# A change to a kernel

A Trainium2 kernel in Tile. Each change is traced through the code before it is run; then its result is given, and at the end why.

## The inputs

From the reference program:

~~~python
kernel_name = 'mk_seq_postln_d2_jaxref_r4_8a5948'
~~~

The reference program's inputs, by name, type and shape:

~~~text
L0_attn_x: float32 [4, 1024, 256]
L0_attn_Wq: float32 [256, 256]
L0_attn_Wk: float32 [256, 256]
L0_attn_Wv: float32 [256, 512]
L0_attn_Wg: float32 [256, 512]
L0_attn_Wgk1: float32 [256, 16]
L0_attn_Wgk2: float32 [16, 256]
L0_attn_bgk2: float32 [256]
L0_attn_Wo: float32 [512, 256]
L0_attn_rms_w: float32 [128]
L0_ffn_ln_gamma: float32 [256]
L0_ffn_ln_beta: float32 [256]
L0_ffn_router_w: float32 [8, 256]
L0_ffn_gate_up_w: float32 [8, 1536, 256]
L0_ffn_down_w: float32 [8, 256, 768]
L0_ffn_shared_gate_up_w: float32 [512, 256]
L0_ffn_shared_down_w: float32 [256, 256]
L1_attn_Wq: float32 [512, 256]
L1_attn_bq: float32 [512]
L1_attn_Wk: float32 [512, 256]
L1_attn_bk: float32 [512]
L1_attn_Wv: float32 [256, 256]
L1_attn_bv: float32 [256]
L1_attn_Wo: float32 [256, 256]
L1_attn_bo: float32 [256]
L1_attn_head_norm_w: float32 [16, 16]
L1_attn_lq1: float32 [16, 16]
L1_attn_lk1: float32 [16, 16]
L1_attn_lq2: float32 [16, 16]
L1_attn_lk2: float32 [16, 16]
L1_ffn_Wr: float32 [256, 8]
L1_ffn_Wi: float32 [8, 256, 256]
L1_ffn_Wo: float32 [8, 256, 256]
~~~

## The kernel

This version passes the check below. Parts that the changes do not touch are left out, as marked.

~~~python
from contextlib import ExitStack
from itertools import zip_longest
import numpy as np
import concourse.bass as bass
import concourse.tile as tile
from concourse import mybir
from concourse.bass import ts
from concourse.masks import make_causal_mask, make_identity
from concourse._compat import with_exitstack
F32 = mybir.dt.float32
AF = mybir.ActivationFunctionType
ALU = mybir.AluOpType
AX = mybir.AxisListType
PSUM = bass.MemoryType.PSUM
P = 128
D = 256
DC = D // P
S = 1024
NT = S // P
E = 8
GH, GV, CH = 4, 512, 64
# ... lines 22 to 24 left out
AH, HD = 16, 16
LAMBDA_INIT = 0.2
SL = 32
VW = HD + 1
class Ctx:
    def __init__(self, tc, const, xres):
        self.tc, self.nc = tc, tc.nc
        self.const, self.xres = const, xres
# ... lines 33 to 42 left out
def layernorm(c, pool, out, src, eps=1e-5):
    nc = c.nc
    st = pool.tile([P, 6], F32, tag="ln_st", name="ln_st")
# ... lines 46 to 50 left out
def bc(ap, axis, n):
    a = ap.unsqueeze(axis)
    shape = list(a.shape)
    shape[axis] = n
    return a.to_broadcast(shape)
def top2(c, pool, logits, n):
    nc = c.nc
    def new(shape, name):
        return pool.tile(shape, F32, tag=name, name=name)
# ... lines 60 to 70 left out
    def first(src, k):
# ... lines 72 to 75 left out
        rk = new([P, n, E], f"t_rk{k}")
# ... lines 77 to 87 left out
def layer0_attention(c, B, x, xT, wq, wk, wv, wg, wgk1, wgk2a, wo, rms_w, router):
    tc, nc, ident = c.tc, c.nc, c.ident
    NG = 4
    GT = NG * P
    with ExitStack() as es:
        wp = es.enter_context(tc.tile_pool(name="a0_w", bufs=1))
        io = es.enter_context(tc.tile_pool(name="a0_io", bufs=2))
        gp = es.enter_context(tc.tile_pool(name="a0_g", bufs=2))
        sp = es.enter_context(tc.tile_pool(name="a0_s", bufs=2))
        st = es.enter_context(tc.tile_pool(name="a0_st", bufs=4))
        ps = es.enter_context(tc.tile_pool(name="a0_ps", bufs=2, space=PSUM))
        ps1 = es.enter_context(tc.tile_pool(name="a0_ps1", bufs=1, space=PSUM))
# ... lines 100 to 109 left out
        wv_s = weight(wv, GV, "wv_s")
        wo_s = wp.tile([P, GH, D], F32)
# ... lines 112 to 148 left out
        for grp in range(B * S // GT):
# ... lines 150 to 189 left out
            for pr in range(2):
                bp = ps1.tile([P, NG, P], F32, tag="bp", name="bp")
# ... lines 192 to 207 left out
                rp = ps1.tile([P, 2, D], F32, tag="bp", name="rp")
# ... lines 209 to 217 left out
            for tt in range(NG):
                vp = ps.tile([P, GV], F32, tag="proj", name="vp")
                rows(vp, wv_s, 0, GV, tt)
                nc.scalar.copy(v[:, tt, :], vp)
            for tt in range(NG):
# ... lines 223 to 236 left out
                before = []
                for ch in range(2):
# ... lines 239 to 245 left out
                    last = tt * P + ch * CH + CH - 1
# ... lines 247 to 270 left out
                sq = sp.tile([P, GH, P], F32, bufs=1)
                nc.scalar.activation(sq, op.rearrange("p (h f) -> p h f", h=GH), AF.Square)
                ss = st.tile([P, GH], F32)
# ... lines 274 to 281 left out
                tp = ps1.tile([P, GH, P], F32, tag="tp", name="tp")
# ... lines 283 to 286 left out
                yp = ps1.tile([P, D], F32, tag="tp", name="yp")
# ... lines 288 to 293 left out
        for _ in ahead:
            pass
def transposed(c, ps, tag, src):
    tp = ps.tile([P, DC, P], F32, tag=tag, name="tp")
    for d in range(DC):
        c.nc.tensor.transpose(tp[:, d, :], src[:, ts(d, P)], c.ident)
    return tp
class Router:
    def __init__(self, c, es, B, gamma, beta, rwT, sguT, sdT):
        tc, nc = c.tc, c.nc
        T = B * S
        TT = T // P
        U32 = mybir.dt.uint32
        kp = es.enter_context(tc.tile_pool(name="r0_k", bufs=1))
        st = es.enter_context(tc.tile_pool(name="r0_st", bufs=4))
        self.es2 = ExitStack()
        wp = self.es2.enter_context(tc.tile_pool(name="r0_w", bufs=1, side="right"))
        sp = self.es2.enter_context(tc.tile_pool(name="r0_s", bufs=1, side="right"))
# ... lines 312 to 332 left out
        at = wp.tile([P, 2, TT], F32)
# ... lines 334 to 337 left out
        def shared(b, h, pg, pu, py):
# ... lines 339 to 349 left out
            for i in range(HB // P):
                acc = c.xres[b * NT + h * (HB // P) + i]
                yp = py[0].tile([P, D], F32, tag=py[1], name="yp")
# ... lines 353 to 355 left out
        def route(b, py, pg, pu):
            lg = sp.tile([P, NT, E], F32, tag="lgs", name="lgs")
            xns = []
            for i in range(NT):
                h, k = divmod(i, HB // P)
# ... lines 361 to 364 left out
                xns.append(xn)
                layernorm(c, st, xn, c.xres[b * NT + i])
                yield
                tp = transposed(c, py[0], py[1], xn)
                for d in range(DC):
                    nc.vector.tensor_scalar(
                        nT[:, d, ts(k, P)], tp[:, d, :], gb[:, 0, d : d + 1], gb[:, 1, d : d + 1],
                        ALU.mult, ALU.add,
                    )
                yield
                lp = py[0].tile([P, E], F32, tag=py[1], name="lg")
                mm(nc, lp, [(nT[:, d, ts(k, P)], rw[:, d, :]) for d in range(DC)])
                nc.scalar.copy(lg[:, i, :], lp)
                yield
                if k == HB // P - 1 and b < B - 2:
                    yield from shared(b, h, pg, pu, py)
            _, oh1, oh2, v1, v2 = top2(c, sp, lg, NT)
            yield
            bs = ts(b, NT)
            nc.vector.tensor_copy(ohs[:, 0, bs, :], oh1)
            nc.vector.tensor_copy(ohs[:, 1, bs, :], oh2)
            d2 = sp.tile([P, NT], F32)
            nc.vector.tensor_tensor(d2, v2, v1, ALU.subtract)
            nc.scalar.activation(d2, d2, AF.Exp)
            g1 = sp.tile([P, NT], F32)
            nc.vector.tensor_scalar(g1, d2, 1.0, None, ALU.add)
            nc.vector.reciprocal(gates[:, 0, bs], g1)
            nc.vector.tensor_tensor(gates[:, 1, bs], d2, gates[:, 0, bs], ALU.mult)
            oh = sp.tile([P, NT, E], F32)
            nc.vector.tensor_tensor(oh, oh1, oh2, ALU.add)
# ... lines 395 to 397 left out
            for i in range(b * NT, b * NT + NT):
                nc.vector.tensor_tensor(free[:, i + 1, :], nt[:, 1, i - b * NT, :], free[:, i, :], ALU.add)
            row = sp.tile([P, NT, E], F32)
            nc.vector.tensor_tensor(row, nt[:, 0], free[:, bs, :], ALU.add)
            for k, o in enumerate((oh1, oh2)):
                r = sp.tile([P, NT, E], F32, tag=f"r{k}", name=f"r{k}")
                nc.vector.tensor_tensor(r, row, o, ALU.mult)
                nc.vector.tensor_reduce(at[:, k, bs], r, AX.X, ALU.add)
            ri = sp.tile([P, 2, NT], U32)
            nc.vector.tensor_copy(ri, at[:, :, bs])
            for i in range(NT):
                for k in range(2):
                    s = nc.gpsimd.indirect_dma_start(
                        rows, bass.IndirectOffsetOnAxis(ap=ri[:, k, i : i + 1], axis=0), xns[i], None
                    )
                    for o in sent:
                        tc.declare_no_dep(s.ins, o.ins, reason="no two tokens have the same row")
                    sent.append(s)
                yield
        self.kp, self.st, self.gb = kp, st, gb
        self.ohs, self.gates, self.at, self.free, self.iEW = ohs, gates, at, free, iEW
        self.route, self.shared = route, shared
def layer0_ffn(c, es0, B, r, wpk):
    tc, nc = c.tc, c.nc
    T = B * S
    TT = T // P
    RB = 256
    NB = 2 * T // RB + E - 1
    NJ = RB // P
    U32 = mybir.dt.uint32
    W1 = DC * 2 * FF
    st0 = r.st
    yp0 = es0.enter_context(tc.tile_pool(name="f0_yt", bufs=3, reuse_waits="tile"))
    ohs, gates, at, free, iEW, gb, rows = r.ohs, r.gates, r.at, r.free, r.iEW, r.gb, r.rows
    with ExitStack() as es:
        wp = es.enter_context(tc.tile_pool(name="f0_w", bufs=1, reuse_waits="tile"))
        ep = es.enter_context(tc.tile_pool(name="f0_e", bufs=2, reuse_waits="tile"))
        sp = es.enter_context(tc.tile_pool(name="f0_s", bufs=3, reuse_waits="tile"))
        pt = es.enter_context(tc.tile_pool(name="f0_pt", bufs=2, space=PSUM, reuse_waits="tile"))
        pg = es.enter_context(tc.tile_pool(name="f0_pg", bufs=2, space=PSUM, reuse_waits="tile"))
        pu = es.enter_context(tc.tile_pool(name="f0_pu", bufs=2, space=PSUM, reuse_waits="tile"))
        py = es.enter_context(tc.tile_pool(name="f0_py", bufs=2, space=PSUM, reuse_waits="tile"))
        outs = tc.dram_tile([NB * RB, D], F32, name="f0_outs")
        def count(shape, pattern, base, mult):
            k = wp.tile(shape, F32, name=f"n{len(consts)}", tag=f"n{len(consts)}")
            nc.gpsimd.iota(k, pattern=pattern, base=base, channel_multiplier=mult, allow_small_or_imprecise_dtypes=True)
            consts.append(k)
# ... lines 445 to 452 left out
        rest = (
            step for b in range(B - 2, B) for h in range(2) for step in r.shared(b, h, ps[1], ps[2], ps[0])
        )
        for k, _ in enumerate(r.route(B - 1, *ps)):
            if k > 3 * NT and k % 2:
                next(rest, None)
# ... lines 459 to 462 left out
        first = wp.tile([P, E + 1], F32)
        nc.vector.memset(first, 0.0)
        nb = wp.tile([P, E], F32)
        nc.vector.tensor_reduce(nb, more, AX.X, ALU.add)
        for e in range(E):
            nc.vector.tensor_tensor(first[:, e + 1 : e + 2], first[:, e : e + 1], nb[:, e : e + 1], ALU.add)
        of = wp.tile([P, NB, E], F32)
        lt = wp.tile([P, NB, E], F32)
        nc.vector.tensor_tensor(of, bc(iNB, 2, E), bc(first[:, 0:E], 1, NB), ALU.is_ge)
        nc.vector.tensor_tensor(lt, bc(iNB, 2, E), bc(first[:, 1 : E + 1], 1, NB), ALU.is_lt)
        nc.vector.tensor_tensor(of, of, lt, ALU.mult)
        def pick(v, name):
            nc.vector.tensor_tensor(lt, of, bc(v, 1, NB), ALU.mult)
            r = wp.tile([P, NB], F32, tag=name, name=name)
            nc.vector.tensor_reduce(r, lt, AX.X, ALU.add)
# ... lines 478 to 480 left out
        nc.vector.tensor_scalar(ex, ex, float(P), iP, ALU.mult, ALU.add)
        nc.vector.tensor_copy(wi, ex)
        off = wp.tile([P, E], F32)
        nc.vector.scalar_tensor_tensor(off, first[:, 0:E], -float(RB), iEW, ALU.mult, ALU.add)
        end = wp.tile([P, E], F32)
        nc.vector.tensor_scalar(end, free[:, TT, :], -1.0, None, ALU.add)
        start = pick(off, "start")
        nc.vector.scalar_tensor_tensor(start, iNB, float(RB), start, ALU.mult, ALU.add)
        last = pick(end, "last")
        xf = wp.tile([P, NB, NJ], F32)
        nc.vector.tensor_tensor(xf, bc(start, 2, NJ), bc(iJ, 1, NB), ALU.add)
        nc.vector.tensor_tensor(xf, xf, bc(last, 2, NJ), ALU.min)
        xi = wp.tile([P, NB, NJ], U32)
        nc.vector.tensor_copy(xi, xf)
        for _ in rest:
            pass
# ... lines 497 to 500 left out
        nc.vector.tensor_reduce(less, of2, AX.X, ALU.add)
        nc.vector.tensor_tensor(less, at, less, ALU.subtract)
        yi = r.kp.tile([P, 2, TT], U32, name="yi", tag="yi")
        nc.vector.tensor_copy(yi, less)
        def rows_of(i):
            w = ep.tile([P, W1 + NF * D], F32, tag="w", name="w")
            nc.gpsimd.indirect_dma_start(w, None, wpk, bass.IndirectOffsetOnAxis(ap=wi[:, i : i + 1], axis=0))
            tp = pt.tile([P, DC, NJ, P], F32, tag="t", name="tx")
            for j in range(NJ):
                x = sp.tile([P, D], F32, tag="xg", name="xg", bufs=4)
                nc.gpsimd.indirect_dma_start(
                    x, None, rows, bass.IndirectOffsetOnAxis(ap=xi[:, i, j : j + 1], axis=0)
                )
                for d in range(DC):
                    nc.tensor.transpose(tp[:, d, j, :], x[:, ts(d, P)], c.ident)
            nT = sp.tile([P, DC, RB], F32, tag="nTb", name="nTb", bufs=2)
            for d in range(DC):
                nc.vector.tensor_scalar(
                    nT[:, d, :], tp[:, d].rearrange("p j q -> p (j q)"), gb[:, 0, d : d + 1],
                    gb[:, 1, d : d + 1], ALU.mult, ALU.add,
# ... lines 521 to 523 left out
        for i in range(NB):
            w1, w2, nT = ahead
            hT = sp.tile([P, NF, RB], F32, tag="hT", name="hT", bufs=2)
            for f in range(0, NF, 2):
                gps = pg.tile([P, 2, RB], F32, tag="g", name="gpb")
                ups = pu.tile([P, 2, RB], F32, tag="u", name="upb")
                for k in range(2):
                    mm(nc, gps[:, k, :], [(w1[:, d, ts(f + k, P)], nT[:, d, :]) for d in range(DC)])
                for k in range(2):
                    mm(nc, ups[:, k, :], [(w1[:, d, ts(NF + f + k, P)], nT[:, d, :]) for d in range(DC)])
                sg = sp.tile([P, 2, RB], F32, tag="sg", name="sgb")
                nc.scalar.activation(sg, gps, AF.Silu)
                nc.vector.tensor_tensor(hT[:, f : f + 2, :], ups, sg, ALU.mult)
            if i + 1 < NB:
                ahead = rows_of(i + 1)
            yp = py.tile([P, NJ, D], F32, tag="y", name="ypb")
            for j in range(NJ):
                mm(nc, yp[:, j, :], [(hT[:, f, ts(j, P)], w2[:, f, :]) for f in range(NF)])
# ... lines 542 to 571 stand in the diff
        nc.sync.dma_start(wv_s, wvT.rearrange("(c p) f -> p c f", p=P))
        wo_s = wp.tile([P, DC, D], F32)
        nc.sync.dma_start(wo_s, woT.rearrange("(c p) f -> p c f", p=P))
        hw = wp.tile([P, DC], F32)
        nc.sync.dma_start(hw, hnw.rearrange("(c p) -> p c", p=P), allow_slow_non_contiguous=True)
        for d in range(DC):
            nc.vector.tensor_scalar(
                wo_s[:, d, :], wo_s[:, d, :], hw[:, d : d + 1], 1.0 - LAMBDA_INIT, ALU.mult, ALU.mult
            )
        bqk_b = wp.tile([P, 2, 512], F32)
        nc.sync.dma_start(bqk_b, bqk.partition_broadcast(P))
        bv_b = wp.tile([P, D], F32)
        nc.sync.dma_start(bv_b, bv.partition_broadcast(P))
        bo_b = wp.tile([P, D], F32)
        nc.sync.dma_start(bo_b, bo.partition_broadcast(P))
        tr = wp.tile([P, NT, 2, 3, 8], F32)
        nc.sync.dma_start(tr, trig.rearrange("(t p) u k f -> p t u k f", p=P))
        lam = wp.tile([P, AH, 2], F32)
        nc.vector.memset(lam, 1.0)
        ls = wp.tile([P, 2, AH], F32)
        with tc.tile_pool(name="a1_l", bufs=1, reuse_waits="tile") as lpool:
            lq = lpool.tile([P, 4, AH, HD], F32)
            nc.sync.dma_start(lq, lqk.partition_broadcast(P))
            lp = lpool.tile([P, 2, AH, HD], F32)
            nc.vector.tensor_tensor(lp[:, 0], lq[:, 0], lq[:, 1], ALU.mult)
            nc.vector.tensor_tensor(lp[:, 1], lq[:, 2], lq[:, 3], ALU.mult)
            nc.vector.tensor_reduce(ls, lp, AX.X, ALU.add)
        nc.scalar.activation(ls, ls, AF.Exp)
        ld = wp.tile([P, AH], F32)
        nc.vector.tensor_tensor(ld, ls[:, 1, :], ls[:, 0, :], ALU.subtract)
        nc.vector.tensor_scalar(lam[:, :, 1], ld, LAMBDA_INIT, None, ALU.subtract)
        BF = mybir.dt.bfloat16
        maskneg = wp.tile([P, 4, P], BF)
        ident16 = wp.tile([P, P], BF)
        with tc.tile_pool(name="a1_k", bufs=1, reuse_waits="tile") as kp:
            mask32 = kp.tile([P, P], F32)
# ... lines 608 to 617 stand in the diff
            nc.gpsimd.memset(w, 0.0)
            nc.gpsimd.memset(w[:, 1, :, HD : HD + 1], 1.0)
            qks.append(w)
        for i in range(2):
            va = wp.tile([P, NT, UH * VW + SL - VW], F32, tag=f"va{i}", name=f"va{i}")
            nc.gpsimd.memset(va, 1.0)
            vas.append(va)
# ... lines 625 to 666 stand in the diff
                for h in range(2):
                    turner.tensor_tensor(
                        r2[:, :, :, h, :], qk[:, :, :, 1 - h, :], bc(tr[:, i, :, 1 + h, :], 2, NS), ALU.mult
# ... lines 670 to 759 stand in the diff
                for j, q0 in parts:
                    if j >= qc * NQ:
                        nc.gpsimd.affine_select(
                            out=e[:, :, at : at + P], in_=e[:, :, at : at + P],
                            pattern=[[0, 2], [1, P]], compare_op=ALU.is_ge, fill=0.0,
# ... lines 765 to 785 stand in the diff
                rl = st.tile([P, NQ, 4], F32, tag="rl", name="rl")
                nc.vector.reciprocal(rl, tp[:, :, :, HD])
                h0 = hh * UH + 2 * g
                nc.vector.tensor_tensor(
                    rl, rl, bc(lam[:, h0 : h0 + 2, :].rearrange("p h k -> p (h k)"), 1, NQ), ALU.mult
                )
                on = sp.tile([P, NQ, 4, HD], F32, tag="on", name="on")
# ... lines 793 to 878 stand in the diff
    with ExitStack() as es:
        wp = es.enter_context(tc.tile_pool(name="f1_w", bufs=1, reuse_waits="tile"))
        lp = es.enter_context(tc.tile_pool(name="f1_l", bufs=2, reuse_waits="tile"))
        sp = es.enter_context(tc.tile_pool(name="f1_s", bufs=3, reuse_waits="tile"))
        st = es.enter_context(tc.tile_pool(name="f1_st", bufs=4, reuse_waits="tile"))
        pt = es.enter_context(tc.tile_pool(name="f1_pt", bufs=2, space=PSUM, reuse_waits="tile"))
        pl = es.enter_context(tc.tile_pool(name="f1_pl", bufs=1, space=PSUM, reuse_waits="tile"))
        py = es.enter_context(tc.tile_pool(name="f1_py", bufs=5, space=PSUM, reuse_waits="tile"))
        rw = wp.tile([P, DC, E], F32)
        nc.sync.dma_start(rw, wr.rearrange("(c p) e -> p c e", p=P))
        ws = [wp.tile([P, DC, EC, D], F32, tag=f"w{i}", name=f"w{i}") for i in range(E // EC)]
        for e in range(E):
            a = lp.tile([P, DC, D], F32, tag="wi", name="wi")
            nc.sync.dma_start(a, wiT[e].rearrange("(c p) f -> p c f", p=P))
            b = lp.tile([P, DC, D], F32, tag="wo", name="wo")
            nc.sync.dma_start(b, wo[e].rearrange("(c p) f -> p c f", p=P))
            wps = py.tile([P, DC, D], F32, tag="yp", name="wps")
            for d in range(DC):
                mm(nc, wps[:, d, :], [(a[:, h, ts(d, P)], b[:, h, :]) for h in range(DC)])
            nc.scalar.copy(ws[e // EC][:, :, e % EC, :], wps)
        xTs = [wp.tile([P, DC, P], F32, tag=f"xT{t}", name=f"xT{t}") for t in range(B * NT)]
        combs = []
        def route(b):
            lg = pl.tile([P, NT, E], F32, tag="lg", name="lg")
            for i in range(NT):
                t = b * NT + i
                tp = transposed(c, pt, "tp", c.xres[t])
                nc.scalar.copy(xTs[t], tp)
                mm(nc, lg[:, i, :], [(xTs[t][:, d, :], rw[:, d, :]) for d in range(DC)])
                yield
            pr, oh1, oh2, _, _ = top2(c, sp, lg, NT)
            oh = sp.tile([P, NT, E], F32)
            nc.vector.tensor_tensor(oh, oh1, oh2, ALU.add)
            comb = wp.tile([P, NT, E], F32, tag=f"comb{b}", name=f"comb{b}")
            nc.vector.tensor_tensor(comb, pr, oh, ALU.mult)
            combs.append(comb)
        def mix(t):
            acc, comb = c.xres[t], combs[t // NT]
            for j in range(E // EC):
                yp = py.tile([P, EC, D], F32, tag="yp", name="yp")
                mm(nc, yp, [(xTs[t][:, d, :], ws[j][:, d]) for d in range(DC)])
                for k in range(EC):
                    e = j * EC + k
                    nc.vector.scalar_tensor_tensor(
                        acc, yp[:, k, :], comb[:, t % NT, e : e + 1], acc, ALU.mult, ALU.add
                    )
            y = sp.tile([P, D], F32)
            layernorm(c, st, y, acc)
            nc.sync.dma_start(out[ts(t, P), :], y)
        for _ in route(0):
            pass
        for b in range(B):
            ahead = route(b + 1) if b + 1 < B else iter(())
            for i in range(NT):
                mix(b * NT + i)
                next(ahead, None)
            for _ in ahead:
                pass
@with_exitstack
def kernel_body(ctx, tc, a, out, phases=(0, 1, 2, 3)):
    nc = tc.nc
    T = a["x"].shape[0]
    B = T // S
    const = ctx.enter_context(tc.tile_pool(name="const", bufs=1))
    xpool = ctx.enter_context(tc.tile_pool(name="xres", bufs=1))
    xres = [xpool.tile([P, D], F32, tag=f"x{t}", name=f"x{t}") for t in range(T // P)]
    c = Ctx(tc, const, xres)
    c.ident = const.tile([P, P], F32, name="ident", tag="ident")
    make_identity(nc, c.ident)
    c.neghalf = const.tile([P, 1], F32, name="neghalf", tag="neghalf")
    nc.vector.memset(c.neghalf, -0.5)
    c.rev = const.tile([P, E], F32, name="rev", tag="rev")
    for e in range(E):
        nc.vector.memset(c.rev[:, e : e + 1], float(E - e))
    router = Router(c, ctx, B, a["m_gamma"], a["m_beta"], a["m_rwT"], a["m_sguT"], a["m_sdT"])
    if 0 in phases:
        layer0_attention(
            c, B, a["x"], a["xT"], a["g_wq"], a["g_wk"], a["g_wv"], a["g_wg"], a["g_wgk1"], a["g_wgk2"],
            a["g_wo"], a["g_rms"], router,
        )
# ... lines 959 to 972 stand in the diff
        for t in range(T // P):
            nc.sync.dma_start(out[ts(t, P), :], xres[t])
def rope_table():
    half = HD // 2
    inv = (np.float32(1.0) / np.float32(10000.0) ** (np.arange(half, dtype=np.float32) / np.float32(half)))
    ang = np.arange(S, dtype=np.float32)[:, None] * inv.astype(np.float32)[None, :]
    cos, sin = np.cos(ang), np.sin(ang)
    k = np.stack([cos, -sin, sin], axis=1)
    return np.ascontiguousarray(np.stack([k * np.float32(HD**-0.5), k], axis=1).astype(np.float32))
def experts(gu, dn):
    gu = gu.reshape(E, DC, P, 2 * FF).transpose(0, 2, 1, 3).reshape(E * P, -1)
    dn = dn.reshape(E, NF, P, D).transpose(0, 2, 1, 3).reshape(E * P, -1)
    return np.concatenate([gu, dn], axis=1)
def layouts(i):
    def t(w):
        return np.swapaxes(np.asarray(w), -1, -2)
    x = np.asarray(i["L0_attn_x"]).reshape(-1, D)
    wq, wk = np.asarray(i["L1_attn_Wq"]), np.asarray(i["L1_attn_Wk"])
    bq, bk = np.asarray(i["L1_attn_bq"]), np.asarray(i["L1_attn_bk"])
    wqk = np.concatenate([wq.reshape(2, 256, D), wk.reshape(2, 256, D)], axis=1)
    bqk = np.concatenate([bq.reshape(2, 256), bk.reshape(2, 256)], axis=1)
    got = {
        "x": x,
        "xT": t(x),
# ... lines 997 to 1010 left out
        "d_wqkT": wqk.transpose(2, 0, 1),
        "d_bqk": bqk,
        "d_wvT": t(i["L1_attn_Wv"]),
        "d_bv": i["L1_attn_bv"],
        "d_woT": t(i["L1_attn_Wo"]),
        "d_bo": i["L1_attn_bo"],
        "d_hnw": np.asarray(i["L1_attn_head_norm_w"]).reshape(-1),
        "d_lqk": np.stack([np.asarray(i[f"L1_attn_{n}"]) for n in ("lq1", "lk1", "lq2", "lk2")]),
        "d_trig": rope_table(),
# ... lines 1020 to 1023 left out
    return {n: np.ascontiguousarray(np.asarray(v)) for n, v in got.items()}
def build(arrays, phases=(0, 1, 2, 3)):
    import concourse.bacc as bacc
    nc = bacc.Bacc("TRN2", target_bir_lowering=False, num_devices=1)
    aps = {
        n: nc.dram_tensor(f"in_{n}", v.shape, mybir.dt.from_np(v.dtype), kind="ExternalInput").ap()
        for n, v in arrays.items()
    }
    out = nc.dram_tensor("out_x", arrays["x"].shape, F32, kind="ExternalOutput").ap()
# ... lines 1033 to 1035 left out
def kernel(**inputs):
    from concourse.bass_utils import run_bass_kernel_spmd
    arrays = layouts(inputs)
    nc = build(arrays)
    r = run_bass_kernel_spmd(nc, [{f"in_{n}": v for n, v in arrays.items()}], core_ids=[0])
    return r.results[0]["out_x"].reshape(np.asarray(inputs["L0_attn_x"]).shape)
~~~

## The check

Each version is built for the chip and then run in the instruction-level simulator with its race detector on. The run must end, and the outputs must be finite and agree with the reference within bounds. A version can fail by a data race, a semaphore race, a deadlock, NaN or inf, wrong values, a read of memory that it has not written, or a refusal by the build. The simulator fills memory that was never written with NaN and refuses most reads of bytes that still belong to an earlier tile. Tile gives a tile its slot at its first write; tiles of one tag take their slots in the order in which the code first writes them, while other ready work may be reordered; a deadlock over slots is found when the kernel is built.

## Change 1, to the kernel above

~~~diff
--- before.py
+++ after.py
@@ -542,30 +542,34 @@
             y = sp.tile([P, NJ, D], F32, tag="yb", name="yb")
             nc.scalar.copy(y, yp)
             nc.sync.dma_start(outs[ts(i, RB), :].rearrange("(j p) d -> p j d", p=P), y)
-    def combine(t):
+    def combine(t, after=None):
         acc = c.xres[t]
         for k in range(2):
             y = yp0.tile([P, D], F32, tag="yt", name="yt")
-            nc.gpsimd.indirect_dma_start(
+            f = nc.gpsimd.indirect_dma_start(
                 y, None, outs, bass.IndirectOffsetOnAxis(ap=yi[:, k, t : t + 1], axis=0)
             )
+            if after is not None:
+                tc.add_manual_dep(
+                    f.ins, after.ins.name, mybir.DependencyInfo(mybir.DependencyClass.NoSync, mybir.DependencyReason.DATA),
+                    reason="not before it is wanted",
+                )
             nc.vector.scalar_tensor_tensor(acc, y, gates[:, k, t : t + 1], acc, ALU.mult, ALU.add)
         layernorm(c, st0, acc, acc)
     return combine
-def layer1_attention(c, B, wqkT, bqk, wvT, bv, woT, bo, hnw, lqk, trig, combine):
-    tc, nc, ident = c.tc, c.nc, c.ident
+class Layer1Attention:
     UH = AH // 2
     NG = UH // 2
     NS = 2 * UH
     QC = 512
     NQ = QC // P
-    LAG = 1
-    BIG = 3.0e38
-    with ExitStack() as es:
+    STEPS = 20
+    LAG = STEPS + 2
+    def __init__(self, c, es, wqkT, bqk, wvT, bv, woT, bo, hnw, lqk, trig):
+        tc, nc, ident = c.tc, c.nc, c.ident
+        UH, NS = self.UH, self.NS
+        BIG = 3.0e38
         wp = es.enter_context(tc.tile_pool(name="a1_w", bufs=1, reuse_waits="tile"))
-        pp = es.enter_context(tc.tile_pool(name="a1_p", bufs=3, space=PSUM, reuse_waits="tile"))
-        po = es.enter_context(tc.tile_pool(name="a1_o", bufs=1, space=PSUM, reuse_waits="tile"))
-        pm = es.enter_context(tc.tile_pool(name="a1_m", bufs=1, space=PSUM, reuse_waits="tile"))
         wqk_s = wp.tile([P, DC, 2, 512], F32)
         nc.sync.dma_start(wqk_s, wqkT.rearrange("(c p) u f -> p c u f", p=P))
         wv_s = wp.tile([P, DC, D], F32)
@@ -608,10 +612,6 @@
             make_causal_mask(nc, mask32, mask_val=-1e30)
             nc.vector.tensor_copy(maskneg, bc(mask32, 1, 4))
             nc.vector.tensor_copy(ident16, ident)
-        bp = es.enter_context(tc.tile_pool(name="a1_b", bufs=2, reuse_waits="tile"))
-        sp = es.enter_context(tc.tile_pool(name="a1_s", bufs=2, reuse_waits="tile"))
-        ee = es.enter_context(tc.tile_pool(name="a1_e", bufs=4, reuse_waits="tile"))
-        st = es.enter_context(tc.tile_pool(name="a1_st", bufs=4, reuse_waits="tile"))
         qks, vas, tops = [], [], []
         for i in range(2):
             w = wp.tile([P, 2, NS, SL], F32, tag=f"qks{i}", name=f"qks{i}")
@@ -625,42 +625,57 @@
             top = wp.tile([P, 4, NT, 8], F32, tag=f"top{i}", name=f"top{i}")
             nc.gpsimd.memset(top, BIG)
             tops.append(top)
-        turn = 0
+        self.wqk_s, self.wv_s, self.wo_s, self.bqk_b, self.bv_b, self.bo_b = wqk_s, wv_s, wo_s, bqk_b, bv_b, bo_b
+        self.tr, self.lam, self.maskneg, self.ident16 = tr, lam, maskneg, ident16
+        self.qks, self.vas, self.tops = qks, vas, tops
+    def run(self, c, B, combine):
+        tc = c.tc
+        with ExitStack() as es:
+            self.pp = es.enter_context(tc.tile_pool(name="a1_p", bufs=3, space=PSUM, reuse_waits="tile"))
+            self.po = es.enter_context(tc.tile_pool(name="a1_o", bufs=1, space=PSUM, reuse_waits="tile"))
+            self.pm = es.enter_context(tc.tile_pool(name="a1_m", bufs=1, space=PSUM, reuse_waits="tile"))
+            self.bp = es.enter_context(tc.tile_pool(name="a1_b", bufs=2, reuse_waits="tile"))
+            self.sp = es.enter_context(tc.tile_pool(name="a1_s", bufs=2, reuse_waits="tile"))
+            self.ee = es.enter_context(tc.tile_pool(name="a1_e", bufs=4, reuse_waits="tile"))
+            self.st = es.enter_context(tc.tile_pool(name="a1_st", bufs=4, reuse_waits="tile"))
+            for i in range(NT):
+                combine(i)
+            with tc.manual_schedule(engines={mybir.EngineType.PE}):
+                self.steps(c, B, combine)
+    def steps(self, c, B, combine):
+        tc, nc, ident = c.tc, c.nc, c.ident
+        UH, NG, NS, QC, NQ = self.UH, self.NG, self.NS, self.QC, self.NQ
+        pp, po, pm, bp, sp, ee, st = self.pp, self.po, self.pm, self.bp, self.sp, self.ee, self.st
+        wqk_s, wv_s, wo_s, bqk_b, bv_b, bo_b = self.wqk_s, self.wv_s, self.wo_s, self.bqk_b, self.bv_b, self.bo_b
+        tr, lam, maskneg, ident16 = self.tr, self.lam, self.maskneg, self.ident16
         xTs, o, kTs, qTs = {}, {}, {}, {}
         def work(u, name):
             if u == 0:
                 return pp.tile([P, 2, QC], F32, tag="sc", name=name)[:, 0, :]
             return pm.tile([P, QC], F32, tag="m", name=name)
-        def load_x(b, i):
-            if i == 0:
-                xTs[b] = bp.tile([P, DC, S], F32, tag="xT", name="xT", bufs=1)
-            tp = work(2 * b, "tp")[:, 0:D].rearrange("p (d q) -> p d q", d=DC)
-            for d in range(DC):
-                nc.tensor.transpose(tp[:, d, :], c.xres[b * NT + i][:, ts(d, P)], ident)
-            nc.scalar.copy(xTs[b][:, :, ts(i, P)], tp)
-        def to_slots(u, out, src):
-            tp = work(u, "tps").rearrange("p (g q) -> p g q", g=NG)
-            for g in range(NG):
-                nc.tensor.transpose(tp[:, g, :], src[:, 4 * g : 4 * g + 4, :], ident)
-            nc.scalar.copy(out, tp)
         def prepare(u):
-            nonlocal turn
             b, hh = divmod(u, 2)
             kT = kTs[u] = bp.tile([P, NG, S], F32, tag="kT", name="kT")
             qT = qTs[u] = bp.tile([P, NG, S], F32, tag="qT", name="qT")
-            va = vas[u % 2]
-            for i in range(NT):
-                if hh == 0:
-                    load_x(b, i)
-                    yield
-                elif b + 1 < B:
-                    combine(b * NT + NT + i)
-                xT = xTs[b]
-                w = qks[turn]
-                turn = (turn + 1) % 2
+            va = self.vas[u % 2]
+            if hh == 0:
+                xTs[b] = bp.tile([P, DC, S], F32, tag="xT", name="xT", bufs=1)
+            xT = xTs[b]
+            def inputs(tp, i):
+                v = tp.rearrange("p (d q) -> p d q", d=DC)
+                for d in range(DC):
+                    nc.tensor.transpose(v[:, d, :], c.xres[b * NT + i][:, ts(d, P)], ident)
+                nc.scalar.copy(xT[:, :, ts(i, P)], v)
+            def to_slots(out, src):
+                tp = work(u, "tps").rearrange("p (g q) -> p g q", g=NG)
+                for g in range(NG):
+                    nc.tensor.transpose(tp[:, g, :], src[:, 4 * g : 4 * g + 4, :], ident)
+                nc.scalar.copy(out, tp)
+            def turn(i):
+                w = self.qks[i % 2]
                 qkp = work(u, "qkp")
                 mm(nc, qkp, [(xT[:, d, ts(i, P)], wqk_s[:, d, hh, :]) for d in range(DC)])
-                qk = sp.tile([P, 2, NS, 2, 8], F32)
+                qk = sp.tile([P, 2, NS, 2, 8], F32, tag="qk", name="qk")
                 nc.vector.tensor_tensor(qk.rearrange("p u s h f -> p (u s h f)"), qkp, bqk_b[:, hh, :], ALU.add)
                 turner = nc.vector if u == 0 else nc.gpsimd
                 r2 = sp.tile([P, 2, NS, 2, 8], F32, tag="rot2", name="rot2")
@@ -670,90 +685,118 @@
                     )
                 v = qk.rearrange("p u s h f -> p u (s h) f")
                 turner.tensor_tensor(v, v, bc(tr[:, i, :, 0, :], 2, 2 * NS), ALU.mult)
-                turner.tensor_tensor(
+                last = turner.tensor_tensor(
                     w.rearrange("p u s w -> p (u s) w")[:, :, 0:HD],
                     qk.rearrange("p u s h f -> p (u s) (h f)"),
                     r2.rearrange("p u s h f -> p (u s) (h f)"), ALU.add,
                 )
-                yield
-                vp = work(u, "vp")[:, 0 : UH * HD].rearrange("p (h f) -> p h f", f=HD)
+                if hh == 1 and b + 1 < B:
+                    combine(b * NT + NT + i, last)
+            def values(i):
+                m = work(u, "vp")
+                vp = m[:, 0 : UH * HD].rearrange("p (h f) -> p h f", f=HD)
                 mm(nc, vp, [(xT[:, d, ts(i, P)], wv_s[:, d, ts(hh, P)]) for d in range(DC)])
                 nc.vector.tensor_tensor(
                     va[:, i, 0 : UH * VW].rearrange("p (h w) -> p h w", w=VW)[:, :, 0:HD], vp,
                     bv_b[:, ts(hh, P)].rearrange("p (h w) -> p h w", w=HD), ALU.add,
                 )
+                if hh == 0 and i + 1 < NT:
+                    inputs(m[:, UH * HD : UH * HD + D], i + 1)
+            if hh == 0:
+                inputs(work(u, "tp")[:, 0:D], 0)
                 yield
-                to_slots(u, kT[:, :, ts(i, P)], w[:, 1])
-                yield
-                to_slots(u, qT[:, :, ts(i, P)], w[:, 0])
-                yield
+            for i in range(NT + 1):
+                if i < NT:
+                    turn(i)
+                    yield
+                if i:
+                    to_slots(kT[:, :, ts(i - 1, P)], self.qks[(i - 1) % 2][:, 1])
+                    yield
+                if i < NT:
+                    values(i)
+                    yield
+                if i:
+                    to_slots(qT[:, :, ts(i - 1, P)], self.qks[(i - 1) % 2][:, 0])
+                    yield
         banks = [([(i, i, i + 1) for i in range(4)], (slice(0, 4), slice(7, 8)), True)]
         banks += [([(i, i, i + 1) for i in range(4, 8)], (slice(4, 8), slice(7, 8)), True)]
         banks += [([(i, 0, 4)], (slice(i, i + 1), slice(0, 4)), False) for i in range(4, 8)]
         banks += [([(2, 0, 2), (6, 4, 6)], (slice(2, 7, 4), slice(4, 6)), False)]
         banks += [([(3, 0, 2), (7, 4, 6)], (slice(3, 8, 4), slice(4, 6)), False)]
         banks += [([(i, i - 1, i) for i in (1, 3, 5, 7)], (slice(1, 8, 2), slice(6, 7)), False)]
-        def maxima(n):
+        def maxima(n, t):
             u, g = divmod(n, NG)
-            kT, qT, top = kTs[u], qTs[u], tops[n % 2]
-            for parts, (ri, rk), diag in banks:
-                for pair in range(2):
-                    sc = pp.tile([P, 2, QC], F32, tag="sc", name="sc")
-                    if diag:
-                        for half in range(2):
-                            nc.tensor.matmul(
-                                sc[:, half, :], lhsT=ident16, rhs=maskneg.rearrange("p b k -> p (b k)"),
-                                start=True, stop=False,
-                            )
-                    at = 0
-                    for n, (i, k0, k1) in enumerate(parts):
-                        w = (k1 - k0) * P
-                        for half in range(2):
-                            s = 2 * pair + half
-                            sl = slice(SL * s, SL * s + SL)
-                            nc.tensor.matmul(
-                                sc[:, half, at : at + w], lhsT=qT[sl, g, ts(i, P)],
-                                rhs=kT[sl, g, k0 * P : k1 * P], start=not diag,
-                                stop=not diag or n == len(parts) - 1,
-                            )
-                        at += w
-                    out = top[:, 2 * pair : 2 * pair + 2, ri, rk]
-                    nc.vector.tensor_reduce(
-                        out, sc.rearrange("p h (a b k) -> p h a b k", a=out.shape[2], k=P), AX.X, ALU.max,
-                        negate=True,
+            kT, qT, top = kTs[u], qTs[u], self.tops[n % 2]
+            k, pair = divmod(t, 2)
+            parts, (ri, rk), diag = banks[k]
+            sc = pp.tile([P, 2, QC], F32, tag="sc", name="sc")
+            todo = []
+            if diag:
+                for half in range(2):
+                    nc.tensor.matmul(
+                        sc[:, half, :], lhsT=ident16, rhs=maskneg.rearrange("p b k -> p (b k)"),
+                        start=True, stop=False,
                     )
-                    yield
+            at = 0
+            for k, (i, k0, k1) in enumerate(parts):
+                w = (k1 - k0) * P
+                for half in range(2):
+                    s = 2 * pair + half
+                    sl = slice(SL * s, SL * s + SL)
+                    todo.append(
+                        (sc[:, half, at : at + w], qT[sl, g, ts(i, P)], kT[sl, g, k0 * P : k1 * P],
+                         not diag, not diag or k == len(parts) - 1)
+                    )
+                at += w
+            def after():
+                out = top[:, 2 * pair : 2 * pair + 2, ri, rk]
+                nc.vector.tensor_reduce(
+                    out, sc.rearrange("p h (a b k) -> p h a b k", a=out.shape[2], k=P), AX.X, ALU.max,
+                    negate=True,
+                )
+            return todo, after
+        def least(n):
+            u, g = divmod(n, NG)
             nm = st.tile([P, 4, NT], F32, tag="nm", name="nm")
-            nc.vector.tensor_reduce(nm, top, AX.X, ALU.min)
-            tp = pm.tile([4 * NT, P], F32, tag="m", name="tpm")
-            nc.tensor.transpose(tp, nm.rearrange("p s i -> p (s i)"), ident)
-            nmT = st.tile([4 * NT, P], F32, tag="nmT", name="nmT")
-            nc.vector.tensor_copy(nmT, tp)
-            for s in range(4):
-                r = SL * s + HD
-                nc.sync.dma_start(
-                    qT[r : r + 1, g, :].rearrange("o (i q) -> o i q", q=P), nmT[NT * s : NT * s + NT, :]
-                )
-            yield
-        def attend(n):
+            nc.vector.tensor_reduce(nm, self.tops[n % 2], AX.X, ALU.min)
+            def job():
+                tp = pm.tile([4 * NT, P], F32, tag="m", name="tpm")
+                nc.tensor.transpose(tp, nm.rearrange("p s i -> p (s i)"), ident)
+                nmT = st.tile([4 * NT, P], F32, tag="nmT", name="nmT")
+                nc.vector.tensor_copy(nmT, tp)
+                for s in range(4):
+                    r = SL * s + HD
+                    nc.sync.dma_start(
+                        qTs[u][r : r + 1, g, :].rearrange("o (i q) -> o i q", q=P), nmT[NT * s : NT * s + NT, :]
+                    )
+            return job
+        items = []
+        for qc in range(S // QC):
+            d0 = qc * NQ
+            of = [[(j, 0)] for j in range(d0 + 1)] + [[(d0 + 1, P), (d0 + 3, 3 * P)], [(d0 + 2, 2 * P)]]
+            items += [(qc, parts, k == 0, k == len(of) - 1) for k, parts in enumerate(of)]
+        assert 2 * len(items) == self.STEPS and 2 * len(banks) == self.STEPS - 2
+        es_, oas = {}, {}
+        def numerators(n, t):
             u, g = divmod(n, NG)
-            b, hh = divmod(u, 2)
-            kT, qT, va = kTs[u], qTs[u], vas[u % 2]
-            if hh == 0 and g == 0:
-                o[b] = bp.tile([P, NT, AH, HD], F32, tag="o", name="o", bufs=2)
-            def numerators(qc, parts, pair):
-                w = sum(QC - q0 for _, q0 in parts)
-                sc = pp.tile([P, 2, QC], F32, tag="sc", name="sa")
-                at = 0
-                for j, q0 in parts:
-                    for half in range(2):
-                        s = 2 * pair + half
-                        sl = slice(SL * s, SL * s + SL)
-                        nc.tensor.matmul(
-                            sc[:, half, at : at + QC - q0], lhsT=kT[sl, g, ts(j, P)],
-                            rhs=qT[sl, g, qc * QC + q0 : (qc + 1) * QC], start=True, stop=True,
-                        )
-                    at += QC - q0
+            kT, qT = kTs[u], qTs[u]
+            k, other = divmod(t, 2)
+            pair = 1 - other
+            qc, parts, _, _ = items[k]
+            w = sum(QC - q0 for _, q0 in parts)
+            sc = pp.tile([P, 2, QC], F32, tag="sc", name="sa")
+            todo = []
+            at = 0
+            for j, q0 in parts:
+                for half in range(2):
+                    s = 2 * pair + half
+                    sl = slice(SL * s, SL * s + SL)
+                    todo.append(
+                        (sc[:, half, at : at + QC - q0], kT[sl, g, ts(j, P)],
+                         qT[sl, g, qc * QC + q0 : (qc + 1) * QC], True, True)
+                    )
+                at += QC - q0
+            def after():
                 e = ee.tile([P, 2, QC], F32, tag="e", name="e")
                 nc.scalar.activation(e[:, :, 0:w], sc[:, :, 0:w], AF.Exp)
                 at = 0
@@ -765,21 +808,33 @@
                             base=0, channel_multiplier=-1,
                         )
                     at += QC - q0
-                return e
-            def values(oa, es_, qc, parts):
-                at = 0
-                for j, q0 in parts:
-                    for s in range(4):
-                        h = 2 * g + s // 2
-                        nc.tensor.matmul(
-                            oa[SL * s : SL * s + SL, q0:QC],
-                            lhsT=va[:, j, h * VW : h * VW + SL], rhs=es_[s // 2][:, s % 2, at : at + QC - q0],
-                            start=j == 0, stop=j == qc * NQ + 2,
-                        )
-                    at += QC - q0
-            def combine(oa, qc):
-                ot = sp.tile([P, QC], F32, tag="ot", name="ot")
-                nc.scalar.copy(ot, oa)
+                es_[pair] = e
+            return todo, after
+        def values_of(n, k):
+            u, g = divmod(n, NG)
+            b, hh = divmod(u, 2)
+            va = self.vas[u % 2]
+            qc, parts, first, last = items[k]
+            if first:
+                oas[0] = po.tile([P, QC], F32, tag="oa", name="oa")
+            if hh == 0 and g == 0 and k == 0:
+                o[b] = bp.tile([P, NT, AH, HD], F32, tag="o", name="o", bufs=2)
+            oa, ob = oas[0], o[b]
+            at = 0
+            for p, (j, q0) in enumerate(parts):
+                for s in range(4):
+                    h = 2 * g + s // 2
+                    nc.tensor.matmul(
+                        oa[SL * s : SL * s + SL, q0:QC],
+                        lhsT=va[:, j, h * VW : h * VW + SL], rhs=es_[s // 2][:, s % 2, at : at + QC - q0],
+                        start=first and p == 0, stop=last and p == len(parts) - 1,
+                    )
+                at += QC - q0
+            if not last:
+                return None
+            ot = sp.tile([P, QC], F32, tag="ot", name="ot")
+            nc.scalar.copy(ot, oa)
+            def job():
                 tp = pm.tile([P, NQ, 4, SL], F32, tag="m", name="tpo")
                 for i in range(NQ):
                     nc.tensor.transpose(tp[:, i, :, :], ot[:, ts(i, P)], ident)
@@ -793,86 +848,84 @@
                 nc.vector.tensor_tensor(on, tp[:, :, :, 0:HD], bc(rl, 3, HD), ALU.mult)
                 ov = on.rearrange("p q (h k) f -> p q h k f", k=2)
                 nc.gpsimd.tensor_tensor(
-                    o[b][:, qc * NQ : (qc + 1) * NQ, h0 : h0 + 2, :], ov[:, :, :, 0, :], ov[:, :, :, 1, :], ALU.add
+                    ob[:, qc * NQ : (qc + 1) * NQ, h0 : h0 + 2, :], ov[:, :, :, 0, :], ov[:, :, :, 1, :], ALU.add
                 )
-            late = []
-            def finish():
-                oa, done, qc, parts, last = late.pop(0)
-                values(oa, done, qc, parts)
-                if last:
-                    combine(oa, qc)
-            for qc in range(S // QC):
-                d0 = qc * NQ
-                items = [[(j, 0)] for j in range(d0 + 1)]
-                items += [[(d0 + 1, P), (d0 + 3, 3 * P)], [(d0 + 2, 2 * P)]]
-                oa = po.tile([P, QC], F32, tag="oa", name="oa")
-                for k, parts in enumerate(items):
-                    e1 = numerators(qc, parts, 1)
-                    yield
-                    e0 = numerators(qc, parts, 0)
-                    late.append((oa, (e0, e1), qc, parts, k == len(items) - 1))
-                    if len(late) > 1:
-                        finish()
-                    yield
-            finish()
-            yield
+            return job
         def project(b, i):
             t = b * NT + i
             ob = o[b]
-            sq = sp.tile([P, AH, HD], F32)
+            sq = sp.tile([P, AH, HD], F32, tag="sq", name="sq")
             nc.gpsimd.tensor_tensor(sq, ob[:, i], ob[:, i], ALU.mult)
-            ss = st.tile([P, AH], F32)
+            ss = st.tile([P, AH], F32, tag="ss", name="ss")
             nc.vector.tensor_reduce(ss, sq, AX.X, ALU.add)
             rs = rsqrt(c, st, ss, 1.0 / HD, 1e-6, AH, "hn")
             on = sp.tile([P, AH, HD], F32, tag="onn", name="onn")
             nc.gpsimd.tensor_tensor(on, ob[:, i], bc(rs, 2, HD), ALU.mult)
+            xb = sp.tile([P, D], F32, tag="xb", name="xb")
+            nc.gpsimd.tensor_tensor(xb, c.xres[t], bo_b, ALU.add)
+            yield
             tp = transposed(c, pm, "m", on.rearrange("p h f -> p (h f)"))
-            oT = sp.tile([P, DC, P], F32)
+            oT = sp.tile([P, DC, P], F32, tag="oT", name="oT")
             nc.scalar.copy(oT, tp)
-            xb = sp.tile([P, D], F32)
-            nc.gpsimd.tensor_tensor(xb, c.xres[t], bo_b, ALU.add)
             yield
             yp = pm.tile([P, D], F32, tag="m", name="yp")
             mm(nc, yp, [(oT[:, d, :], wo_s[:, d, :]) for d in range(DC)])
             nc.vector.tensor_tensor(xb, yp, xb, ALU.add)
             layernorm(c, st, c.xres[t], xb)
-            yield
-        def taken(gen, n):
-            for _ in range(n):
-                next(gen, None)
-                yield
-        def beside(streams):
-            most = max(n for n, _ in streams)
-            for t in range(most):
-                for n, gen in streams:
-                    if (t + 1) * n // most > t * n // most:
-                        next(gen, None)
-            for _, gen in streams:
-                for _ in gen:
+        U, N, STEPS, LAG = 2 * B, 2 * B * NG, self.STEPS, self.LAG
+        US = STEPS * NG
+        for _ in prepare(0):
+            pass
+        due, soon = [], []
+        prep, left, outs = iter(()), 0, []
+        for s in range(N * STEPS + LAG):
+            n1, t1 = divmod(s, STEPS)
+            n2, t2 = divmod(s - LAG, STEPS)
+            first = maxima(n1, t1) if n1 < N and t1 < STEPS - 2 else ([], lambda: None)
+            second = numerators(n2, t2) if n2 >= 0 else ([], lambda: None)
+            for pieces in zip_longest(first[0], second[0]):
+                for piece in pieces:
+                    if piece is not None:
+                        out, l, r, start, stop = piece
+                        nc.tensor.matmul(out, lhsT=l, rhs=r, start=start, stop=stop)
+            first[1]()
+            second[1]()
+            if soon:
+                job = values_of(*soon.pop())
+                if job:
+                    due.append((s + 1, job))
+            if n2 >= 0 and t2 % 2:
+                soon.append((n2, t2 // 2))
+            if n1 < N and t1 == STEPS - 2:
+                due.insert(0, (s + 1, least(n1)))
+            u, k = divmod(s, US)
+            if u + 1 < U and k == LAG + 2:
+                prep, left = prepare(u + 1), US - k
+            if s % (2 * US) == LAG + 4 and s > 2 * US:
+                b = s // (2 * US) - 1
+                outs = [project(b, i) for i in range(NT)]
+            if outs and (s - LAG) % STEPS == 6:
+                p = outs.pop(0)
+                next(p)
+                for d in (6, 12):
+                    due.append((s + d, lambda p=p: next(p, None)))
+            at = next((i for i, (d, _) in enumerate(due) if d <= s), None)
+            if at is not None:
+                due.pop(at)[1]()
+            elif left:
+                next(prep, None)
+            left -= left > 0
+            if u + 1 < U and k == US - 1:
+                for _ in prep:
                     pass
-        for i in range(NT):
-            combine(i)
-        U, N = 2 * B, 2 * B * NG
-        steps = [NT * (5 if u % 2 == 0 else 4) for u in range(U)]
-        prep = (step for u in range(U) for step in prepare(u))
-        for _ in taken(prep, steps[0]):
-            pass
-        for n in range(N + LAG):
-            streams = []
-            if n < N:
-                streams.append((21, maxima(n)))
-            if n >= LAG:
-                streams.append((21, attend(n - LAG)))
-            u, k = divmod(n, NG)
-            if u + 1 < U and k >= LAG:
-                at = [steps[u + 1] * (k + d - LAG) // (NG - LAG) for d in (0, 1)]
-                streams.append((at[1] - at[0], taken(prep, at[1] - at[0])))
-            if n - LAG >= 2 * NG:
-                streams.append((2, project(*divmod(n - LAG - 2 * NG, 2 * NG))))
-            beside(streams)
-        for m in range(N - 2 * NG, N):
-            for _ in project(*divmod(m, 2 * NG)):
-                pass
+        if soon:
+            due.append((0, values_of(*soon.pop())))
+        for _, job in due:
+            job()
+        outs = [project(B - 1, i) for i in range(NT)]
+        for _ in range(3):
+            for p in outs:
+                next(p, None)
 def layer1_ffn(c, B, wr, wiT, wo, out):
     tc, nc = c.tc, c.nc
     EC = 2
@@ -959,14 +1012,15 @@
     else:
         for t in range(T // P):
             nc.sync.dma_start(xres[t], a["x"][ts(t, P), :])
+    second = Layer1Attention(
+        c, ctx, a["d_wqkT"], a["d_bqk"], a["d_wvT"], a["d_bv"], a["d_woT"], a["d_bo"], a["d_hnw"], a["d_lqk"],
+        a["d_trig"],
+    )
     if 1 in phases:
         combine = layer0_ffn(c, ctx, B, router, a["m_w"])
         router.es2.close()
     if 2 in phases:
-        layer1_attention(
-            c, B, a["d_wqkT"], a["d_bqk"], a["d_wvT"], a["d_bv"], a["d_woT"], a["d_bo"], a["d_hnw"], a["d_lqk"],
-            a["d_trig"], combine,
-        )
+        second.run(c, B, combine)
     if 3 in phases:
         layer1_ffn(c, B, a["e_wr"], a["e_wiT"], a["e_wo"], out)
     else:
~~~

### Trace

1. The diff in order.
 - `combine` gains `after` and a NoSync edge on the gather of tag `yt`.
 - `layer1_attention` becomes a class. Pool `a1_w` opens before `layer0_ffn`; the PSUM and work pools open in `run`.
 - PE goes under `manual_schedule`. `LAG` is now 22 steps.
 - `prepare` is reordered: `qks[i % 2]`, and `inputs` shares the `vp` bank.
 - `maxima` and `numerators` return matmul lists plus `after`. The dictionaries `es_` and `oas` replace tuples.
 - `least`, `values_of` and `project` become deferred jobs on `pm` tag `m` (1 slot), `sp` (2 slots) and `st` (4 slots).
 - A new step loop and tail replace `beside`. `kernel_body` builds the class earlier.

2. `combine`. Is the edge legal? It is passed only when `hh == 1`, so u is odd and `turner` is gpsimd, the engine that issues the gather. `last` is traced first, so an edge making the gather follow it points backwards. The tile `y` keeps its own tracked dependency, so NoSync hides no data.

3. Space. The `a1_w` tiles come to about 41 KiB: `wqk_s` 8192, `qks` 2×4096, `vas` 2×4832, `bqk_b` 4096 and smaller ones. They now also coexist with the `f0_*` and `f1_*` pools. `FF` and some tiles are in unseen lines, so no total is formed here. During `run` the set of pools is the old one. PSUM there: `sc` 3×2 banks, `oa` 1, `m` 1, which is 8.

4. `prepare`. At i=0: `turn(0)`, then `values(0)`, which calls `inputs(..., 1)`. At i=1: `turn(1)` writes `qks[1]`, then `qks[0][:, 1]`, `values(1)`, `qks[0][:, 0]`. At i=2 `turn(2)` rewrites `qks[0]` after both reads. At i=8 only the slots of 7 remain. `m[:, 128:384]` fits 512 columns, and the `vp` group has ended before the transposes write. Each `xT` chunk is written before `turn` reads it.

5. Slots of `kT`, `qT` and `vas`. `prepare(u + 1)` starts at s = 80u+24. The last numerators of u-1 are at 80u+21 and its last `values_of` at 80u+22. Two buffers suffice.

6. `least(n)`. It is called at s = 20n+18, after the 18 `maxima` pieces (t = 0 to 17). Its job is inserted at index 0 and runs at 20n+19; numerators of n begin at 20n+22. The rows of `qT` are written in time.

7. Do `es_[0]` and `es_[1]` belong to the same item in `values_of`? With n2=0:
 - t2=0: `es_[1]` = item 0 (e#0).
 - t2=1: `es_[0]` = item 0 (e#1); then `soon.append((0, 0))`.
 - t2=2: `second[1]()` runs first and sets `es_[1]` = item 1 (e#2); only then does `values_of(*soon.pop())` run, for item 0.
 Heads s=2,3 therefore use item 1's numerators with item 0's values. The old tuple `(e0, e1)` prevented this.
 At t2=4, `es_[1]` = item 2, `[(2, 256)]`, w=256. `values_of(0, 1)` reads columns 0:384 and 384:512 of it, and 256:512 were never written by `activation(e[:, :, 0:w], ...)`. This is the fifth `e` in 4 slots, so those bytes held e#0. That is a certain bad read in the simulator, if the build gets through.

8. `project` inside the loop. One starts every 20 steps, with its second and third phases due 6 and 12 steps later. At most one is normally open, so two slots of `onn`, `oT` and `xb` are enough. For b=0 `outs` is set at s=186, and `o[0]` is completed by jobs due from s=183. The last of its eight starts at s=328, before `o[2]` is wanted at about 343.

9. The tail: `outs = [project(B - 1, i) for i in range(NT)]`, then `for _ in range(3): for p in outs: next(p, None)`. This advances eight projects through phase 1, then all eight through phase 2, then all eight through phase 3. Phase 2 is
 `tp = transposed(c, pm, "m", ...)`, `oT = sp.tile(... tag="oT")`, `nc.scalar.copy(oT, tp)`.
 Phase 3 is `yp = pm.tile(... tag="m")` and `mm(nc, yp, [(oT[...], wo_s[...])...])`.
 Tag `m` is thus first written in the order tp0, tp1, ..., tp7, yp0, ..., in one slot. Tag `oT` has two slots.
 - tp0, then copy to oT0; the `m` slot is free.
 - tp1, then copy to oT1; the `m` slot is free.
 - tp2 is written. Its copy needs the slot of oT0, whose last reader is the `mm` into yp0.
 - yp0 needs the `m` slot after tp3 to tp7, by tag order.
 - tp3 needs the `m` slot, which is held by tp2 until its copy runs.
 The cycle is copy(oT2) → mm(yp0) → tp3 → copy(oT2).

10. Can reordering break it? The order within tag `m` is fixed by the code, so yp0 cannot pass tp3, whatever `manual_schedule` does to PE. Would more slots exist? `self.sp` has `bufs=2` and `self.pm` has `bufs=1`, with no `bufs` override on these tiles. `transposed` passes `tag=tag`, here `"m"`, so tp does sit in that slot.

11. Tag `xb` in the same tail: xb2 in phase 1 needs xb0 released by `layernorm(c, st, c.xres[t], xb)` in phase 3. That wait stalls gpsimd work too, and phase 3 of project 0 lies behind the cycle of step 9. It only adds to the same hang.

12. Weighing. Two faults are certain. The mixed `es_` entries give a read of unwritten, formerly owned bytes, plus wrong sums, but only once the program runs. The slot cycle of the tail holds on every schedule and is met while the kernel is built, which comes first. The forecast is a deadlock over the `m` and `oT` slots found at build.

Verdict before the run: it deadlocks (chance of passing: 2 in 100).

### Result

The version deadlocked.

~~~text
DeadlockException: Deadlock detected!
Tile xb_21751 (needed by I-21752, InstTensorTensor from kernel.py::865) is waiting for a slot of tag 'xb' (without tag= or offset=, a tile's tag is its name) of pool 'a1_s' (bufs=2); all of that tag's slots are held by xb_21727, xb_21739.
Tile tp_22117 (needed by I-22118, InstMatmult from kernel.py::299) is waiting for a slot of tag 'tp' (without tag= or offset=, a tile's tag is its name) of pool 'f1_pt' (bufs=2); all of that tag's slots are held by tp_22105, tp_22111.
Tile tp_21828 (needed by I-21829, InstMatmult from kernel.py::299) is waiting for a slot of tag 'm' of pool 'a1_m' (bufs=1); all of that tag's slots are held by tp_21823.
Tile oT_21826 (needed by I-21827, InstTensorCopy from kernel.py::869) is waiting for a slot of tag 'oT' (without tag= or offset=, a tile's tag is its name) of pool 'a1_s' (bufs=2); all of that tag's slots are held by oT_21816, oT_21821.
Tile onn_21785 (needed by I-21786, InstTensorTensor from kernel.py::863) is waiting for a slot of tag 'onn' (without tag= or offset=, a tile's tag is its name) of pool 'a1_s' (bufs=2); all of that tag's slots are held by onn_21761, onn_21773.
If the tiles on a line above must be live at the same time, raise bufs= for their tag or give some of them another tag.
  line 1093, in kernel: nc = build(arrays)
  line 1087, in build: with tile.TileContext(nc) as tc:
~~~

## Trying a fix

Step 9 found this cycle: `tp_21828` wants the one `m` slot, `oT_21826` waits behind `oT_21816` and `oT_21821`, and `onn_21785` and `xb_21751` queue likewise. Each project must finish before the next. Step 7's mixed `es_` needs each item's pair captured when queued.

~~~diff
--- before.py
+++ after.py
@@ -811,5 +811,5 @@
                 es_[pair] = e
             return todo, after
-        def values_of(n, k):
+        def values_of(n, k, es_):
             u, g = divmod(n, NG)
             b, hh = divmod(u, 2)
@@ -896,5 +896,5 @@
                     due.append((s + 1, job))
             if n2 >= 0 and t2 % 2:
-                soon.append((n2, t2 // 2))
+                soon.append((n2, t2 // 2, (es_[0], es_[1])))
             if n1 < N and t1 == STEPS - 2:
                 due.insert(0, (s + 1, least(n1)))
@@ -924,7 +924,7 @@
             job()
         outs = [project(B - 1, i) for i in range(NT)]
-        for _ in range(3):
-            for p in outs:
-                next(p, None)
+        for p in outs:
+            for _ in p:
+                pass
 def layer1_ffn(c, B, wr, wiT, wo, out):
     tc, nc = c.tc, c.nc
~~~

Each tail project now writes tp, oT, yp and ends before the next starts, so one `m` slot and two of `oT`, `onn` and `xb` suffice. The captured pair belongs to one item; three `e` tiles are live when `values_of` runs, below four. The `f1_pt` line of the message should fall with the rest. Remaining risks are the earlier `a1_w` space, whose total rests on left-out lines, and a fault that the deadlock hid. Chance of passing: 85 in 100.

The patched version passed the check.

The run confirms that the slot deadlock is gone and that the `a1_w` total, left open because of left-out lines, fits. The `es_` hunk was not tested alone, and the version was not run on a chip. "Each project must finish before the next" is too strong: two may be open if phase 3 of one precedes phase 2 of the next but one. The patch cures the fault, adds that order and gives up the interleaving of the tail's projects.

## Why change 1 failed

The rule is the check's own: tiles of one tag are first written in the order in which the code writes them. A slot's last reader must therefore not wait, through the order of any tag, on the tile that needs that slot. Before the change each project of the tail ran to its end before the next began, so every `oT` was read, and every `xb` released, before a third was wanted.

On a chip. The build stops while the instructions are being ordered, so no program exists and nothing reaches a chip.

The trace in hindsight. Step 9 decided the case and holds.

Step 11's "That wait stalls gpsimd work too" does not hold for all gpsimd work: `onn_21761` and `onn_21773` hold slots although traced after the waiting `xb_21751`, so other later gpsimd work passed it.

The counts in steps 3 to 8 hold when redone.

The fault of step 7, the overwritten `es_[pair]`, is real by the code, but its outcome was not run.

To carry over. When staged generators are advanced phase by phase instead of one after another, write out the first-write order of each shared tag and check that no slot's last reader waits, through those orders, on the tile that needs that slot. When the stages also pass tiles through a dictionary, check that no entry is overwritten before its delayed reader takes it.
